# A change to a kernel

A Trainium2 kernel in raw Bass. Each change is traced through the code before it is run; then its result is given, and at the end why.

## The inputs

From the reference program:

~~~python
kernel_name = 'mk_seq_postln_d1_jaxref_r4_a90ee1'
~~~

The reference program's inputs, by name, type and shape:

~~~text
L0_attn_x: float32 [1, 4096, 512]
L0_attn_Wq: float32 [2048, 512]
L0_attn_Wk: float32 [512, 512]
L0_attn_Wv: float32 [512, 512]
L0_attn_Wo: float32 [512, 2048]
L0_ffn_SU_ug: float32 [512]
L0_ffn_SU_dp: float32 [2048]
L0_ffn_Wscale_ug: float32 [4096]
L0_ffn_Wscale_dp: float32 [512]
L0_ffn_W_up: float32 [2048, 512]
L0_ffn_W_gate: float32 [2048, 512]
L0_ffn_W_down: float32 [512, 2048]
~~~

## The kernel

This version passes the check below. Parts that the changes do not touch are left out, as marked.

~~~python
from contextlib import ExitStack
import numpy as np
import concourse.bass as bass
from concourse import mybir
F32 = mybir.dt.float32
F32R = mybir.dt.float32r
ALU = mybir.AluOpType
ACT = mybir.ActivationFunctionType
AX_X = mybir.AxisListType.X
P = 128
T = 4096
D = 512
DC = D // P
H, KV, HD = 16, 4, 128
G = H // KV
MT = 512
NM = T // MT
CH = 128
NCH = MT // CH
# ... lines 20 to 22 left out
def f32(ap):
    return ap.bitcast(F32)
# ... lines 25 to 46 left out
NT = 3
XS = 3
NR = KV * (G + 1)
# ... lines 50 to 62 left out
def slot_free(e, m):
    r = e[1] * (G + 1) + e[2]
    back = NT if r >= NR % NT else NR % NT
    tile, last = divmod(r - back, NR)
# ... lines 67 to 70 left out
def phase_a(nc, xT, wq, wk, wv, cosT, sinT, consts, wd, sd, wsd, num_d, den_d, wd_d):
    ctx = ExitStack()
    with ctx:
        def sb(name, shape, dt=F32, c=ctx):
            return c.enter_context(nc.sbuf_tensor(name, shape, dt))
        def sem(name):
            return ctx.enter_context(nc.semaphore(name))
# ... lines 78 to 91 left out
        pst = ctx.enter_context(nc.psum_tensor("pst", [P, KV * HD], F32))
        w_in = [sem(f"w_in{i}") for i in range(6)]
        c_in, w_hi, zeroed = sem("c_in"), sem("w_hi"), sem("zeroed")
# ... lines 95 to 98 left out
        passed = sem("passed_a")
# ... lines 100 to 116 left out
        with pro:
            NS, NQ, QC = 3, 4, D // 4
            stage = sb("stage", [P, NS, 2048], F32, pro)
# ... lines 120 to 129 left out
            w_lo = [pro.enter_context(nc.semaphore(f"w_lo{i}")) for i in range(NS)]
            had_in, sd_in, had_ready, sd_ready, f_bf, f_hi, f_lo, f_mm, f_w, f_out, state_zero = (
                pro.enter_context(nc.semaphore(n)) for n in
# ... lines 133 to 143 left out
            def flat(a):
                return a.rearrange("p b n -> p (b n)")
# ... lines 146 to 149 left out
            def _(sp):
# ... lines 151 to 154 left out
                def load_weights(i):
                    if i >= NS:
                        sp.wait_ge(w_lo[i % NS], i // NS)
                    sp.dma_start(stage[:, i % NS, :], parts[i][0]).then_inc(w_in[i], 16)
# ... lines 159 to 220 left out
            def _(dve):
                def butterflies(q):
                    dve.wait_ge(f_in[q % 2], 16 * (q // 2) + 16)
                    src, dst = fa[q % 2], fb
                    for k, h in enumerate((1, 2)):
                        i = src[:].rearrange("p (a b c) n -> p b a (c n)", b=2, c=h)
                        o = dst[:].rearrange("p (a b c) n -> p b a (c n)", b=2, c=h)
                        if q or k:
                            dve.wait_ge(f_bf, 4 * q + 2 * k)
                        nc.vector.tensor_tensor(o[:, 0], i[:, 0], i[:, 1], ALU.add).then_inc(f_bf, 1)
                        nc.vector.tensor_tensor(o[:, 1], i[:, 0], i[:, 1], ALU.subtract).then_inc(f_bf, 1)
                        src, dst = dst, src
                def scale(q):
# ... lines 234 to 255 left out
            def _(pe):
# ... lines 257 to 260 left out
                for q in range(NQ):
                    pe.wait_ge(f_lo, q + 1)
                    for o in range(4):
# ... lines 264 to 267 left out
                        for i in range(4):
                            w = hadn if bin(o & i).count("1") % 2 else hadp
                            for f in (fh[q % 2], fl[q % 2]):
                                last = nc.tensor.matmul(pf[k % 6][:, :], w[:, :], flat(f[:, 4 * i:4 * i + 4]), start=(n == 0),
# ... lines 272 to 297 left out
        def _(pe):
            def body(m, events):
                for kind, g, c, d in events:
# ... lines 301 to 307 left out
                    if kind == "J":
                        wh, wl = (wkh[:, g], wkl[:, g]) if c == 0 else (wqh[:, G * g + c - 1], wql[:, G * g + c - 1])
                        k = 0
                        for b in range(DC):
                            if (g, c) == (0, 0):
                                pe.wait_ge(xt_ready, m * DC + (d * DC + b + 1))
                            for w, x in ((wh, xh), (wh, xl), (wl, xh)):
                                last = nc.tensor.matmul(bank[:, :], w[:, b, :], x[:, b, :], start=(k == 0), stop=(k == 11))
                                k += 1
                        last.then_inc(job_done, 1)
                    elif kind == "V":
                        tok = slice(g * CH, (g + 1) * CH)
                        k = 0
                        for b in range(DC):
                            for x, w in ((xh, wvh), (xh, wvl), (xl, wvh)):
                                last = nc.tensor.matmul(bank[:, :], x[:, b, tok], w[:, b, :], start=(k == 0), stop=(k == 11))
                                k += 1
                        last.then_inc(job_done, 1)
                    elif kind == "T":
                        pe.wait_ge(f_done, rope_number((kind, g, 0, d), m) + 1)
                        for q in range(NCH):
                            last = nc.tensor.transpose(bank[:, q * CH:(q + 1) * CH], Kf[:, q * CH:(q + 1) * CH], ident[:, :])
                        last.then_inc(job_done, 1)
                    elif kind == "C":
# ... lines 332 to 334 left out
                        for k, (a, b) in enumerate(((qh, qh), (qh, ql), (ql, qh))):
                            last = nc.tensor.matmul(out, a[:, 0, tok], b[:, 1:, tok], start=(k == 0), stop=(k == 2))
                        last.then_inc(sc_done, 1)
                    elif kind == "U":
# ... lines 339 to 347 left out
                        for k, (a, b) in enumerate(((Sh, qh), (Sh, ql), (Sl, qh))):
                            last = nc.tensor.matmul(num, a[:, :], b[:, 1:, tok], start=False, stop=(k == 2))
# ... lines 350 to 353 left out
                        for k, (a, b) in enumerate(((kh, Vh), (kh, Vl), (kl, Vh))):
                            last = nc.tensor.matmul(pst[:, hd], a[:, c, :], b[:, c, hd], start=False, stop=(k == 2),
                                                    skip_group_check=True)
                        last.then_inc(unit_done, 1)
                    elif kind == "D":
# ... lines 359 to 366 left out
        def _(act):
            def body(m, events):
                for e in events:
# ... lines 370 to 374 left out
                    if kind == "S":
# ... lines 376 to 379 left out
                        nc.scalar.activation(tb[s][0:64, :], bank[64:128, :], ACT.Copy)
                        nc.scalar.activation(tb[s][64:128, :], bank[0:64, :], ACT.Copy).then_inc(shifted, 1)
# ... lines 382 to 386 left out
                    elif kind == "L":
                        src = Kf if c == 0 else tb[(g * (G + 1) + c) % NT]
                        act.wait_ge(f_done, rope_number(e, m) + 1)
                        nc.scalar.activation(Qh[g % 2][:, c, :], src[:, :], ACT.Copy).then_inc(hi_done, 1)
                    elif kind == "W":
                        if not is_start(m):
                            act.wait_ge(unit_done, m * NU + ((KV - 1) * NCH + g + 3))
                        nc.scalar.activation(Vh[:, g, :], bank[:, :], ACT.Copy).then_inc(v_hi, 1)
                    elif kind == "K":
                        nc.scalar.activation(Kth[g % 2][:].rearrange("p c e -> p (c e)"), bank[:, :],
                                             ACT.Copy).then_inc(t_hi, 1)
                    elif kind == "P":
                        act.wait_ge(product, product_number(e, m) + 1)
                        act.wait_ge(d_done, product_number(e, m) + 1)
                        nc.scalar.activation(Ph[:, :], ta[(g * (G + 1) + c) % NT][:, :], ACT.Copy).then_inc(p_hi, 1)
                    elif kind == "X":
# ... lines 403 to 405 left out
                        nc.scalar.activation(xh[:, g, :], xst[:, g % XS, :], ACT.Copy).then_inc(x_hi, 1)
                    elif kind == "A":
                        act.wait_ge(sc_done, m * NU + u + 1)
                        act.wait_ge(unit_done, m * NU + u + 1)
                        nc.scalar.activation(Ah[u % 2][:].rearrange("p h t -> p (h t)"), psc[u % 2][:, :],
                                             ACT.Copy).then_inc(a_hi, 1)
                    elif kind == "N":
                        gn = ((u + 1) % NU) // NCH
                        act.wait_ge(unit_done, m * NU + u + 3)
                        nc.scalar.activation(Sh[:, :], pst[:, gn * HD:(gn + 1) * HD], ACT.Copy).then_inc(s_hi, 1)
            bodies(act, body)
        @block.vector
        def _(dve):
            def body(m, events):
                for e in events:
# ... lines 421 to 425 left out
                    if kind == "S":
# ... lines 427 to 429 left out
                        nc.vector.tensor_tensor(ta[s][:, :], bank[:, :], cosb[:, :], ALU.mult).then_inc(bank_free, 1)
                    elif kind == "R":
                        dve.wait_ge(sin_done, rope_number(e, m) + 1)
                        dve.wait_ge(bank_free, job_number("J", g, c, m, d) + 3)
                        nc.vector.tensor_tensor(ta[s][:, :], ta[s][:, :], tb[s][:, :], ALU.add).then_inc(rot_done, 1)
                    elif kind == "E":
                        dve.wait_ge(relu_done, rope_number(e, m) + 1)
                        dst = Kf if c == 0 else tb[s]
                        nc.vector.scalar_tensor_tensor(out=dst[:, :], in0=tb[s][:, :], scalar=1.0, in1=ta[s][:, :],
                                                       op0=ALU.min, op1=ALU.add).then_inc(f_done, 1)
                        dve.wait_ge(f_done, rope_number(e, m) + 1)
                        if c == 0:
                            z = m * KV + (d * KV + g + 1)
                            nc.vector.tensor_tensor_scan(zc[:, :], Kf[:, :], Kf[:, :], carry[:, g:g + 1], ALU.add,
# ... lines 444 to 446 left out
                        else:
                            dve.wait_ge(z_scan, m * KV + (d * KV + g + 1))
                            nc.vector.tensor_tensor(ta[s][:, :], tb[s][:, :], zc[:, :], ALU.mult).then_inc(product, 1)
                    elif kind == "W":
                        dve.wait_ge(v_hi, m * NCH + (NCH + g + 1))
                        nc.vector.tensor_tensor(Vl[:, g, :], bank[:, :], f32(Vh[:, g, :]),
                                                ALU.subtract).then_inc(bank_free, 1)
                    elif kind == "K":
                        z = m * KV + (d * KV + g + 1)
                        dve.wait_ge(t_hi, z)
                        nc.vector.tensor_tensor(Ktl[g % 2][:].rearrange("p c e -> p (c e)"), bank[:, :],
                                                f32(Kth[g % 2][:].rearrange("p c e -> p (c e)")),
                                                ALU.subtract).then_inc(bank_free, 1)
                    elif kind == "X":
                        dve.wait_ge(x_hi, m * DC + (DC + g + 1))
                        nc.vector.tensor_tensor(xl[:, g, :], xst[:, g % XS, :], f32(xh[:, g, :]),
                                                ALU.subtract).then_inc(xt_ready, 1)
                    elif kind == "A":
                        dve.wait_ge(a_hi, m * NU + u + 1)
                        nc.vector.tensor_tensor(Al[u % 2][:].rearrange("p h t -> p (h t)"), psc[u % 2][:, :],
                                                f32(Ah[u % 2][:].rearrange("p h t -> p (h t)")),
                                                ALU.subtract).then_inc(sc_free, 1)
                    elif kind == "N":
                        gn = ((u + 1) % NU) // NCH
                        dve.wait_ge(s_hi, m * NU + u + 1)
                        nc.vector.tensor_tensor(Sl[:, :], pst[:, gn * HD:(gn + 1) * HD], f32(Sh[:, :]),
                                                ALU.subtract).then_inc(s_lo, 1)
# ... lines 474 to 478 left out
                    elif kind == "Y":
                        dve.wait_ge(d_done, m * H + (d * H + (g + 1) * G + 1))
# ... lines 481 to 484 left out
        def _(pool):
            def body(m, events):
                for e in events:
                    kind, g, c, d = e
                    s = (g * (G + 1) + c) % NT
                    if kind == "S":
# ... lines 491 to 493 left out
                        nc.gpsimd.tensor_tensor(tb[s][:, :], tb[s][:, :], sinb[:, :], ALU.mult).then_inc(sin_done, 1)
                    elif kind == "L":
                        src = Kf if c == 0 else tb[s]
                        pool.wait_ge(hi_done, rope_number(e, m) + 1)
                        nc.gpsimd.tensor_tensor(Ql[g % 2][:, c, :], src[:, :], f32(Qh[g % 2][:, c, :]),
                                                ALU.subtract).then_inc(lo_done, 1)
                    elif kind == "P":
                        pool.wait_ge(p_hi, product_number(e, m) + 1)
                        nc.gpsimd.tensor_tensor(Pl[:, :], ta[s][:, :], f32(Ph[:, :]), ALU.subtract).then_inc(p_lo, 1)
                    elif kind == "A":
                        u = g * NCH + c
                        pool.wait_ge(sc_free, m * NU + u + 3)
                        nc.gpsimd.sem_inc(passed, 1)
                        for a in (Ah[u % 2], Al[u % 2]):
                            ins = nc.gpsimd.affine_select(out=a[:, :, :], in_=a[:, :, :], compare_op=ALU.is_ge, fill=0.0,
                                                          base=0, pattern=[[0, G], [1, CH]], channel_multiplier=-1)
# ... lines 510 to 512 left out
        def _(sp):
            def load_x(m, blocks, ahead, nxt):
                for c in blocks:
                    sp.wait_ge(xt_ready, m * DC + (DC + ahead))
                    sp.dma_start(xst[:, c % XS, :], xT[(m + nxt) % NM, :, c, :]).then_inc(xst_in[c], 16)
            def body(m, events):
                last = isinstance(m, int)
                for u in range(NU):
                    g, c = divmod(u, NCH)
                    if u == 10 and not last:
                        load_x(m, range(XS, DC), DC - XS, 1)
                        sp.wait_ge(sin_done, m * NR + NR)
                        sp.wait_ge(bank_free, job_number("J", KV - 1, G, m, 0) + 3)
                        sp.dma_start(cosb[:, :], cosT[:, bass.ts(m + 1, MT)]).then_inc(cs_in, 16)
                        sp.dma_start(sinb[:, :], sinT[:, bass.ts(m + 1, MT)]).then_inc(cs_in, 16)
                    if u == 12 and not last:
                        load_x(m, range(XS), DC, 2)
                    sp.wait_ge(num_free, m * NU + u + 3)
                    sp.dma_start(num_d[m * NCH + c, :, g * G:(g + 1) * G, :], no[u % 2][:, :, :]).then_inc(num_out[u % 2], 16)
                    if c == 0:
                        chunks = slice(m * NCH, (m + 1) * NCH) if last else bass.ds(m * NCH, NCH)
                        sp.wait_ge(den_free, m * KV + (g + 2))
                        sp.dma_start(den_d[chunks, g * G:(g + 1) * G, :].rearrange("c h t -> h c t"),
                                     dn[:, :].rearrange("h (c t) -> h c t", c=NCH)).then_inc(den_out, 16)
            load_x(-1, range(XS, DC), DC - XS, 1)
            load_x(-1, range(XS), DC, 2)
            with sp.Fori(0, NM - 1) as m:
                body(m, EVENTS)
            body(NM - 1, EVENTS)
            sp.wait_ge(num_out[0], NM * NU * 8 + 16)
            sp.wait_ge(num_out[1], NM * NU * 8 + 16)
            sp.wait_ge(den_out, NM * KV * 16 + 16)
            for c in range(XS):
                sp.wait_ge(xst_in[c], 16 * (NM + 1))
def phase_b(nc, x, wo, su, consts, num_d, den_d, rden_d, x1_d, x2_d):
    ctx = ExitStack()
    NC = T // CH
    WP = 4
    with ctx:
        def sb(name, shape, dt=F32):
            return ctx.enter_context(nc.sbuf_tensor(name, shape, dt))
        def sem(name):
            return ctx.enter_context(nc.semaphore(name))
        woh, wol = sb("woh", [P, H, D], F32R), sb("wol", [P, H, D], F32R)
# ... lines 557 to 563 stand in the diff
        ol = [sb(f"ol{i}", [P, H, CH], F32R) for i in range(2)]
        x1 = [sb(f"x1{i}", [P, D]) for i in range(2)]
        stats, mv, ve, rstd = sb("stats", [P, 6]), sb("mv", [P, 2]), sb("ve", [P, 1]), sb("rstd", [P, 1])
        xs, xb, xc = sb("xs", [P, DC, MT]), sb("xb", [P, DC, MT]), sb("xc", [P, DC, MT])
        xsh, xsl = sb("xsh", [P, DC, MT], F32R), sb("xsl", [P, DC, MT], F32R)
        x2 = sb("x2", [P, DC, MT])
        suc = sb("suc", [P, DC])
        identb, had, hadr = sb("identb", [P, P]), sb("had", [P, P]), sb("hadr", [P, P], F32R)
        neghalf = sb("neghalf", [P, 1])
        py = [ctx.enter_context(nc.psum_tensor(f"py{i}", [P, D], F32)) for i in range(2)]
        pt = [ctx.enter_context(nc.psum_tensor(f"pt{i}", [P, DC, CH], F32)) for i in range(2)]
        ph = [ctx.enter_context(nc.psum_tensor(f"ph{i}", [P, MT], F32)) for i in range(DC)]
        x_v = x.rearrange("(n p) d -> n p d", p=CH)
        x1_v = x1_d.rearrange("(n p) d -> n p d", p=CH)
        passed, passed_pool = sem("passed_b"), sem("passed_b_pool")
# ... lines 579 to 587 stand in the diff
        y_done = sem("y_done")
        r_done = sem("r_done")
        ln_step, rstd_done, x1_ready = sem("ln_step"), sem("rstd_done"), sem("x1_ready")
        x1_out = [sem("x1_out0"), sem("x1_out1")]
        tr_done = sem("tr_done")
        tr_free = sem("tr_free")
        bf_step, xs_hi = sem("bf_step"), sem("xs_hi")
        xs_lo = sem("xs_lo")
        had_done = sem("had_done")
        had_free = sem("had_free")
# ... lines 598 to 766 stand in the diff
            nc.vector.reciprocal(da[:, :], da[:, :]).then_inc(d_step, 1)
            dve.wait_ge(had_in, 16)
            nc.vector.tensor_copy(hadr[:, :], had[:, :]).then_inc(had_ready, 1)
# ... lines 770 to 860 stand in the diff
        def sb(name, shape, dt=F32, c=ctx):
            return c.enter_context(nc.sbuf_tensor(name, shape, dt))
        def sem(name):
            return ctx.enter_context(nc.semaphore(name))
        wgh, wgl = sb("wgh", [P, FB, DC, P], F32R), sb("wgl", [P, FB, DC, P], F32R)
        wuh, wul = sb("wuh", [P, FB, DC, P], F32R), sb("wul", [P, FB, DC, P], F32R)
        wdf = sb("wdf", [P, FB, D])
        NS = 4
        stage = sb("stage_c", [P, NS, DC * P])
        x2st = sb("x2st", [P, DC, MT])
        x2h, x2l = sb("x2h", [P, DC, MT], F32R), sb("x2l", [P, DC, MT], F32R)
        sg, su2 = sb("sg", [P, FB]), sb("su2", [P, FB])
        neghalf = sb("neghalfc", [P, 1])
        pgu = [ctx.enter_context(nc.psum_tensor(f"pgu{i}", [P, MT], F32)) for i in range(4)]
        pyc = [ctx.enter_context(nc.psum_tensor(f"pyc{i}", [P, D], F32)) for i in range(NCH)]
        x1_v = x1_d.rearrange("(n p) d -> n p d", p=CH)
        out_v = out.rearrange("(n p) d -> n p d", p=CH)
        parts = [[a[:, f].rearrange("p c n -> p (c n)") for a in w] for f in range(FB) for w in ((wg, wgh, wgl), (wu, wuh, wul))]
        w_in = [sem(f"wc_in{i}") for i in range(NS)]
        wd_in = [sem(f"wd_in{i}") for i in range(4)]
        w_hi, w_lo, sc_in, sc_step = sem("wc_hi"), sem("wc_lo"), sem("scale_in"), sem("scale_step")
        passed, set_up = sem("passed_c"), sem("set_up_c")
        x2_in = [sem(f"x2_in{i}") for i in range(DC)]
        x2_hi, x2_lo = sem("x2_hi"), sem("x2_lo")
        gu_done = sem("gu_done")
        gu_free = sem("gu_free")
        tanh_done, h_hi = sem("tanh_done"), sem("h_hi")
        h_lo = sem("h_lo")
        wd_hi, wd_lo = sem("wd_hi"), sem("wd_lo")
        d_done = sem("down_done")
        yb_done = sem("yb_done")
        y_free = sem("y_free")
        lnc_step, rc_done, o_ready = sem("lnc_step"), sem("rc_done"), sem("o_ready")
        x1_in = [sem(f"x1_in{i}") for i in range(NCH)]
        o_out = [sem(f"o_out{i}") for i in range(NCH)]
        wdh, wdl = [sb(f"wdh{i}", [P, D], F32R) for i in range(2)], [sb(f"wdl{i}", [P, D], F32R) for i in range(2)]
        th = [sb(f"th{i}", [P, MT]) for i in range(2)]
        hh, hl = [sb(f"hh{i}", [P, MT], F32R) for i in range(2)], [sb(f"hl{i}", [P, MT], F32R) for i in range(2)]
        x1r = [sb(f"x1r{i}", [P, D]) for i in range(NCH)]
# ... lines 900 to 902 left out
        def _(pe):
            def project(f, up, m, first):
# ... lines 905 to 911 left out
                for c in range(DC):
                    if f == 0 and not up:
                        pe.wait_ge(x2_lo, m * DC + c + 1)
                    for w, x in ((wh, x2h), (wh, x2l), (wl, x2h)):
                        last = nc.tensor.matmul(bank[:, :], w[:, f, c, :], x[:, c, :], start=(k == 0), stop=(k == 11))
                        k += 1
                last.then_inc(gu_done, 1)
            def down(f, m):
# ... lines 920 to 922 left out
                for t in range(NCH):
                    if f == 0:
                        pe.wait_ge(y_free, m * NCH + t + 1)
                    tok = slice(t * CH, (t + 1) * CH)
                    for k, (a, b) in enumerate(((hh, wdh), (hh, wdl), (hl, wdh))):
                        last = nc.tensor.matmul(pyc[t][:, :], a[s][:, tok], b[s][:, :], start=(f == 0 and k == 0),
                                                stop=(f == FB - 1 and k == 2))
                    if f == FB - 1 and t < NCH - 1:
                        last.then_inc(yb_done, 1)
                if f == FB - 1:
                    last.then_inc(yb_done, 1)
                else:
                    last.then_inc(d_done, 1)
# ... lines 936 to 945 left out
            with pe.Fori(1, NM) as m:
                tile(m, False)
            down(FB - 1, NM - 1)
        def used_before(eng, m, f):
            if f >= 2:
                eng.wait_ge(d_done, m * (FB - 1) + f - 1 + 2)
            elif f == 0:
                eng.wait_ge(d_done, m * (FB - 1) + 2)
            else:
                eng.wait_ge(yb_done, m * NCH)
        @block.scalar
        def _(act):
            def weights_hi(f):
                for i in (2 * f, 2 * f + 1):
                    act.wait_ge(w_in[i % NS], 16 * (i // NS + 1))
                    nc.scalar.activation(parts[i][1], stage[:, i % NS, :], ACT.Copy).then_inc(w_hi, 1)
            def tile(m, first):
                for f in range(FB):
                    s = f % 2
                    n = m * 2 * FB + 2 * f
                    if first and f + 1 < FB:
                        weights_hi(f + 1)
                    act.wait_ge(gu_done, n + 1)
                    act.wait_ge(h_lo, m * FB + f + 1)
                    nc.scalar.activation(th[s][:, :], pgu[2 * s][:, :], ACT.Tanh, scale=sg[:, f:f + 1]).then_inc(tanh_done, 1)
# ... lines 971 to 974 left out
                    nc.scalar.activation(wdh[s][:, :], wdf[:, f, :], ACT.Copy).then_inc(wd_hi, 1)
                    if f == FB - 1:
                        for c in range(DC):
                            act.wait_ge(x2_in[c], m * 16 + 32)
                            act.wait_ge(gu_done, m * 2 * FB + 2 * FB)
                            nc.scalar.activation(x2h[:, c, :], x2st[:, c, :], ACT.Copy).then_inc(x2_hi, 1)
                    act.wait_ge(gu_free, n + 2 + 4)
                    nc.scalar.activation(hh[s][:, :], th[s][:, :], ACT.Copy).then_inc(h_hi, 1)
            weights_hi(0)
            for c in range(DC):
                act.wait_ge(x2_in[c], 16)
                nc.scalar.activation(x2h[:, c, :], x2st[:, c, :], ACT.Copy).then_inc(x2_hi, 1)
            act.wait_ge(sc_step, 2)
            tile(0, True)
            with act.Fori(1, NM) as m:
                tile(m, False)
        @block.vector
        def _(dve):
            def weights_lo(f):
                for i in (2 * f, 2 * f + 1):
                    dve.wait_ge(w_hi, i + 1)
                    nc.vector.tensor_tensor(parts[i][2], stage[:, i % NS, :], f32(parts[i][1]), ALU.subtract).then_inc(w_lo, 1)
            def residual(m, t):
# ... lines 998 to 1000 left out
                nc.vector.tensor_tensor(x1r[t][:, :], pyc[t][:, :], x1r[t][:, :], ALU.add).then_inc(y_free, 1)
            def norm(m, t):
                n = m * NCH + t
                dve.wait_ge(y_free, n + 1 + 4)
                nc.vector.bn_stats(stats[:, :], x1r[t][:, :]).then_inc(lnc_step, 1)
                dve.wait_ge(lnc_step, n * 3 + 1)
                nc.vector.sem_inc(passed, 1)
                nc.vector.bn_aggr(mv[:, :], stats[:, :]).then_inc(lnc_step, 1)
                dve.wait_ge(lnc_step, n * 3 + 2)
                nc.vector.tensor_scalar_add(ve[:, :], mv[:, 1:2], EPS).then_inc(lnc_step, 1)
                dve.wait_ge(rc_done, n + 1)
                nc.vector.tensor_scalar(x1r[t][:, :], x1r[t][:, :], mv[:, 0:1], rstd[:, 0:1], ALU.subtract,
                                        ALU.mult).then_inc(o_ready, 1)
            def tile(m, first):
                for f in range(FB):
# ... lines 1016 to 1020 left out
                    nc.vector.scalar_tensor_tensor(out=th[s][:, :], in0=th[s][:, :], scalar=1.0, in1=pgu[2 * s][:, :],
                                                   op0=ALU.add, op1=ALU.mult).then_inc(gu_free, 1)
                    dve.wait_ge(wd_hi, m * FB + f + 1)
                    nc.vector.tensor_tensor(wdl[s][:, :], wdf[:, f, :], f32(wdh[s][:, :]), ALU.subtract).then_inc(wd_lo, 1)
# ... lines 1025 to 1029 left out
                    nc.vector.scalar_tensor_tensor(out=th[s][:, :], in0=pgu[2 * s + 1][:, :], scalar=su2[:, f:f + 1],
                                                   in1=th[s][:, :], op0=ALU.mult, op1=ALU.mult).then_inc(gu_free, 1)
                    if f == FB - 1:
                        for c in range(DC):
                            dve.wait_ge(x2_hi, m * DC + c + DC + 1)
                            nc.vector.tensor_tensor(x2l[:, c, :], x2st[:, c, :], f32(x2h[:, c, :]),
                                                    ALU.subtract).then_inc(x2_lo, 1)
                    dve.wait_ge(h_hi, m * FB + f + 1)
                    nc.vector.tensor_tensor(hl[s][:, :], th[s][:, :], f32(hh[s][:, :]), ALU.subtract).then_inc(h_lo, 1)
                    if f < NCH and not first:
                        norm(m - 1, f)
# ... lines 1041 to 1043 left out
            nc.vector.tensor_tensor(su2[:, :], su2[:, :], sg[:, :], ALU.mult).then_inc(sc_step, 1)
            dve.wait_ge(sc_step, 2)
            weights_lo(0)
            for c in range(DC):
                dve.wait_ge(x2_hi, c + 1)
                nc.vector.tensor_tensor(x2l[:, c, :], x2st[:, c, :], f32(x2h[:, c, :]), ALU.subtract).then_inc(x2_lo, 1)
            tile(0, True)
            with dve.Fori(1, NM) as m:
                tile(m, False)
            for t in range(NCH):
                residual(NM - 1, t)
                norm(NM - 1, t)
        @block.gpsimd
        def _(pool):
            for s, ahead in ((gu_free, 4), (h_lo, 2), (d_done, 2), (y_free, 4)):
                nc.gpsimd.sem_inc(s, ahead)
            nc.gpsimd.memset(neghalf[:], -0.5).then_inc(set_up, 1)
            pool.wait_ge(set_up, 1)
            with pool.Fori(0, NM) as m:
                for t in range(NCH):
                    pool.wait_ge(lnc_step, m * (3 * NCH) + 3 * t + 3)
                    nc.gpsimd.tensor_tensor(rstd[:, :], ve[:, :], neghalf[:, :], ALU.pow).then_inc(rc_done, 1)
        @block.sync
        def _(sp):
            def load_weights(f):
                for i in (2 * f, 2 * f + 1):
                    if i >= NS:
                        sp.wait_ge(w_lo, i - NS + 1)
                    sp.dma_start(stage[:, i % NS, :], (wu if i % 2 else wg)[:, f].rearrange("p c n -> p (c n)"))\
                        .then_inc(w_in[i % NS], 16)
# ... lines 1074 to 1113 left out
def kernel(L0_attn_x, L0_attn_Wq, L0_attn_Wk, L0_attn_Wv, L0_attn_Wo, L0_ffn_SU_ug, L0_ffn_SU_dp,
# ... lines 1115 to 1155 left out
    num_d = scratch("num_scratch", [T // CH, P, H, CH])
    den_d = scratch("den_scratch", [T // CH, H, CH])
    rden_d = scratch("rden_scratch", [T // CH, H * CH])
    x1_d = scratch("x1_scratch", [T, D])
    x2_d = scratch("x2_scratch", [NM, P, DC, MT])
# ... lines 1161 to 1167 left out
~~~

## The check

Each version is built for the chip and then run in the instruction-level simulator with its race detector on. The run must end, and the outputs must be finite and agree with the reference within bounds. A version can fail by a data race, a semaphore race, a deadlock, NaN or inf, wrong values, a read of memory that it has not written, or a refusal by the build. The simulator fills memory that was never written with NaN and refuses most reads of bytes that still belong to an earlier tile. The race detector takes semaphore waits and drains, with what follows from them, as order. Queue order serves between TensorE's matmuls and transposes, except in the row-tile case below; on another engine it does not order a compute instruction's write after an earlier compute instruction's read, whatever the distance. It also counts as data races, when nothing orders them, two engines on one PSUM bank and 32-partition quadrant, reads included; two matmuls from different row tiles of one tiling mode into one bank and quadrant; and two Pool instructions in which different Q7 cores both read or both write the same 16 partitions, the cores being counted from each operand's start partition. A wait on an engine's compute instruction covers its earlier compute instructions. Most reads of SBUF or PSUM bytes last written under another tensor's name are refused, padding included.

## Change 1, to the kernel above

~~~diff
--- before.py
+++ after.py
@@ -557,7 +557,7 @@
         stage = [sb(f"stage_b{i}", [P, H // WP, D]) for i in range(2)]
         da = sb("da", [P, T * H // P])
         nt = [sb(f"nt{i}", [P, H, CH]) for i in range(2)]
-        rrow = [sb(f"rrow{i}", [1, H * CH]) for i in range(2)]
+        rrow = sb("rrow", [P, H * CH])
         rb = [sb(f"rb{i}", [P, H * CH]) for i in range(2)]
         xr = [sb(f"xr{i}", [P, D]) for i in range(2)]
         oh = [sb(f"oh{i}", [P, H, CH], F32R) for i in range(2)]
@@ -579,9 +579,9 @@
         w_in = [sem("wo_in0"), sem("wo_in1")]
         id_in, had_in, su_in, had_ready = sem("id_in"), sem("had_in"), sem("su_in"), sem("had_ready")
         w_hi, w_lo = sem("wo_hi"), sem("wo_lo")
-        d_in, d_step, d_out = sem("d_in"), sem("d_step"), sem("d_out")
+        d_in, d_step, d_out, half_set = sem("d_in"), sem("d_step"), sem("d_out"), sem("half_set")
         nt_in = [sem("nt_in0"), sem("nt_in1")]
-        row_in = [sem("row_in0"), sem("row_in1")]
+        row_in = [sem(f"row_in{i}") for i in range(NCH)]
         xr_in = [sem("xr_in0"), sem("xr_in1")]
         rb_done = sem("rb_done")
         o_done, o_hi, o_lo = sem("o_done"), sem("o_hi"), sem("o_lo")
@@ -598,169 +598,158 @@
         x2_out = sem("x2_out")
         def heads(a, i):
             return a[:, i * (H // WP):(i + 1) * (H // WP)].rearrange("p h n -> p (h n)")
-        def columns_lo(eng, ops, m1):
-            eng.wait_ge(xs_hi, m1)
-            ops.tensor_tensor(xsl[:].rearrange("p c t -> p (c t)"), xc[:].rearrange("p c t -> p (c t)"),
-                              f32(xsh[:].rearrange("p c t -> p (c t)")), ALU.subtract).then_inc(xs_lo, 1)
-        def load_numerators(sp, n, s):
-            row = rden_d[n:n + 1, :] if isinstance(n, int) else rden_d[bass.ds(n, 1), :]
-            sp.dma_start(rrow[s][:, :], row).then_inc(row_in[s], 16)
-            sp.dma_start(nt[s][:, :, :], num_d[n]).then_inc(nt_in[s], 16)
+        def flat(a):
+            return a.rearrange("p c t -> p (c t)")
         block = ctx.enter_context(nc.Block())
-        def before(m, j, k):
-            return (j - k) % NCH, m * NCH + j - k
+        def steps(eng, step):
+            for j in range(NCH):
+                step(0, j, j)
+            with eng.Fori(1, NM - 1) as m:
+                for j in range(NCH):
+                    step(m, j, NCH + j)
+            for j in range(NCH):
+                step(NM - 1, j, NC - NCH + j)
         @block.tensor
         def _(pe):
-            def transposes(jp, n):
-                s = jp % 2
+            def transposes(s, n, at):
                 pe.wait_ge(x1_ready, n + 1)
-                pe.wait_ge(tr_free, n + 1)
+                if at >= 2:
+                    pe.wait_ge(tr_free, n - 1)
                 for c in range(DC):
                     last = nc.tensor.transpose(pt[s][:, c, :], x1[s][:, c * P:(c + 1) * P], identb[:, :])
                 last.then_inc(tr_done, 1)
-            def transform(m1):
-                pe.wait_ge(xs_lo, m1 + 1)
-                pe.wait_ge(had_free, m1 * DC)
+            def transform(mt, first):
+                pe.wait_ge(xs_lo, mt + 1)
+                if not first:
+                    pe.wait_ge(had_free, mt * DC)
                 for c in range(DC):
                     nc.tensor.matmul(ph[c][:, :], hadr[:, :], xsh[:, c, :], start=True, stop=False)
                     last = nc.tensor.matmul(ph[c][:, :], hadr[:, :], xsl[:, c, :], start=False, stop=True)
                     last.then_inc(had_done, 1)
-            def step(m, j, first):
+            def step(m, j, at):
                 n = m * NCH + j
                 s = j % 2
                 pe.wait_ge(o_lo, n + 1)
-                pe.wait_ge(r_done, n + 1)
+                if at >= 2:
+                    pe.wait_ge(r_done, n - 1)
                 k = 0
                 for h in range(H):
-                    if first and j == 0 and h % (H // WP) == 0:
+                    if at == 0 and h % (H // WP) == 0:
                         pe.wait_ge(w_lo, h // (H // WP) + 1)
                     for a, b in ((oh, woh), (oh, wol), (ol, woh)):
                         last = nc.tensor.matmul(py[s][:, :], a[s][:, h, :], b[:, h, :], start=(k == 0), stop=(k == 3 * H - 1))
                         k += 1
-                    if h == 11:
-                        if j or not first:
-                            transposes(*before(m, j, 1))
-                        if j == 2 and not first:
-                            transform(m)
+                    if h == 9 and at >= 1:
+                        transposes(1 - s, n - 1, at - 1)
+                    if h == 12 and j == 3 and at >= NCH:
+                        transform(m - 1, False)
                 last.then_inc(y_done, 1)
             pe.wait_ge(id_in, 16)
             pe.wait_ge(had_ready, 1)
-            for j in range(NCH):
-                step(0, j, True)
-            with pe.Fori(1, NM) as m:
-                for j in range(NCH):
-                    step(m, j, False)
-            transposes(NCH - 1, NC - 1)
-            transform(NM)
+            steps(pe, step)
+            transposes(1, NC - 1, NC - 1)
+            transform(NM - 1, False)
         @block.scalar
         def _(act):
-            def columns(jp, n, stage1):
-                s = jp % 2
+            def weights_hi(i):
+                act.wait_ge(w_in[i % 2], 16 * (i // 2) + 16)
+                nc.scalar.activation(heads(woh, i), flat(stage[i % 2][:]), ACT.Copy).then_inc(w_hi, 1)
+            def upper(s, n, at):
+                act.wait_ge(o_done, n + 1)
+                if at >= 2:
+                    act.wait_ge(y_done, n - 1)
+                nc.scalar.activation(flat(oh[s][:]), flat(nt[s][:]), ACT.Copy).then_inc(o_hi, 1)
+            def columns(s, j, n, stage1):
                 act.wait_ge(tr_done, n + 1)
                 if stage1 is not None:
                     act.wait_ge(bf_step, stage1)
                 for c in range(DC):
-                    last = nc.scalar.activation(xs[:, c, jp * CH:(jp + 1) * CH], pt[s][:, c, :], ACT.Copy,
+                    last = nc.scalar.activation(xs[:, c, j * CH:(j + 1) * CH], pt[s][:, c, :], ACT.Copy,
                                                 scale=suc[:, c:c + 1])
                 last.then_inc(tr_free, 1)
-            def split(m1):
-                act.wait_ge(bf_step, m1 * 4)
-                act.wait_ge(had_free, m1 * DC)
-                nc.scalar.activation(xsh[:].rearrange("p c t -> p (c t)"), xc[:].rearrange("p c t -> p (c t)"),
-                                     ACT.Copy).then_inc(xs_hi, 1)
-            def write_x2(m1, mt):
-                act.wait_ge(x2_out, m1 * 16)
+            def split(mt):
+                act.wait_ge(bf_step, mt * 4 + 4)
+                act.wait_ge(had_done, mt * DC)
+                nc.scalar.activation(flat(xsh[:]), flat(xc[:]), ACT.Copy).then_inc(xs_hi, 1)
+            def evict(mt):
+                act.wait_ge(x2_out, mt * 16)
                 for c in range(DC):
-                    act.wait_ge(had_done, m1 * DC - DC + c + 1)
-                    last = nc.scalar.activation(x2[:, c, :], ph[c][:, :], ACT.Copy, scale=float(D) ** -0.5)
-                    last.then_inc(had_free, 1)
-                act.wait_ge(had_free, m1 * DC + DC)
-                act.dma_start(x2_d[mt], x2[:, :, :]).then_inc(x2_out, 16)
-            def weights_hi(i):
-                act.wait_ge(w_in[i % 2], 16 * (i // 2) + 16)
-                nc.scalar.activation(heads(woh, i), stage[i % 2][:].rearrange("p h n -> p (h n)"), ACT.Copy).then_inc(w_hi, 1)
-            def step(m, j, first):
+                    act.wait_ge(had_done, mt * DC + c + 1)
+                    nc.scalar.activation(x2[:, c, :], ph[c][:, :], ACT.Copy, scale=float(D) ** -0.5).then_inc(had_free, 1)
+            def step(m, j, at):
                 n = m * NCH + j
                 s = j % 2
-                act.wait_ge(o_done, n + 1)
-                act.wait_ge(y_done, n + 1)
-                nc.scalar.activation(oh[s][:].rearrange("p h t -> p (h t)"), nt[s][:].rearrange("p h t -> p (h t)"),
-                                     ACT.Copy).then_inc(o_hi, 1)
-                if j == 2 and not first:
-                    split(m)
-                if j >= 2 or not first:
-                    columns(*before(m, j, 2), m * 4 - 2 if j == 2 and not first else None)
-                if j == 3 and not first:
-                    write_x2(m, m - 1)
+                if at + 1 < NC:
+                    upper(1 - s, n + 1, at + 1)
+                if at >= 1:
+                    columns(1 - s, (j - 1) % NCH, n - 1, m * 4 - 2 if j == 1 and at >= NCH else None)
+                if j == 2 and at >= NCH:
+                    split(m - 1)
+                if j == 3 and at >= NCH:
+                    evict(m - 1)
             for i in range(WP):
                 weights_hi(i)
                 if i == 1:
-                    step(0, 0, True)
+                    upper(0, 0, 0)
             act.wait_ge(su_in, 16)
-            for j in range(1, NCH):
-                step(0, j, True)
-            with act.Fori(1, NM) as m:
-                for j in range(NCH):
-                    step(m, j, False)
-            for k in (2, 1):
-                columns(NCH - k, NC - k, None)
-            split(NM)
-            write_x2(NM, NM - 1)
-            act.wait_ge(x2_out, 16 * NM + 16)
+            steps(act, step)
+            columns(1, NCH - 1, NC - 1, None)
+            split(NM - 1)
+            evict(NM - 1)
         @block.vector
         def _(dve):
-            def norm(jp, n, m_of_n):
-                s = jp % 2
-                dve.wait_ge(y_done, n + 3)
-                dve.wait_ge(x1_out[s], m_of_n * 32 + (jp // 2) * 16)
-                dve.wait_ge(xr_in[s], m_of_n * 32 + (jp // 2) * 16 + 16)
+            def sums(s, n, half, at):
+                dve.wait_ge(y_done, n + 1)
+                if at >= 2:
+                    dve.wait_ge(tr_done, n - 1)
+                    dve.wait_ge(x1_out[s], half * 16)
+                dve.wait_ge(xr_in[s], half * 16 + 16)
                 nc.vector.tensor_tensor(x1[s][:, :], py[s][:, :], xr[s][:, :], ALU.add).then_inc(r_done, 1)
-                dve.wait_ge(r_done, n + 3)
+                dve.wait_ge(r_done, n + 1)
                 nc.vector.bn_stats(stats[:, :], x1[s][:, :]).then_inc(ln_step, 1)
                 dve.wait_ge(ln_step, n * 3 + 1)
                 nc.vector.sem_inc(passed, 1)
                 nc.vector.bn_aggr(mv[:, :], stats[:, :]).then_inc(ln_step, 1)
                 dve.wait_ge(ln_step, n * 3 + 2)
                 nc.vector.tensor_scalar_add(ve[:, :], mv[:, 1:2], EPS).then_inc(ln_step, 1)
+            def norm(s, n):
                 dve.wait_ge(rstd_done, n + 1)
                 nc.vector.tensor_scalar(x1[s][:, :], x1[s][:, :], mv[:, 0:1], rstd[:, 0:1], ALU.subtract,
                                         ALU.mult).then_inc(x1_ready, 1)
-            def butterflies(m1):
-                dve.wait_ge(tr_free, m1 * NCH + 2)
-                base = m1 * 4 - 4
-                for k, (src, dst, v) in enumerate(((xs, xb, "p (a b) t -> p b a t"), (xb, xc, "p (b a) t -> p b a t"))):
-                    i, o = src[:].rearrange(v, b=2), dst[:].rearrange(v, b=2)
-                    if k:
-                        dve.wait_ge(bf_step, base + 2)
-                        dve.wait_ge(xs_lo, m1)
-                    nc.vector.tensor_tensor(o[:, 0], i[:, 0], i[:, 1], ALU.add).then_inc(bf_step, 1)
-                    nc.vector.tensor_tensor(o[:, 1], i[:, 0], i[:, 1], ALU.subtract).then_inc(bf_step, 1)
+            def butterflies(mt, k):
+                if k == 0:
+                    dve.wait_ge(tr_free, mt * NCH + NCH)
+                else:
+                    dve.wait_ge(bf_step, mt * 4 + 2)
+                    dve.wait_ge(xs_lo, mt)
+                src, dst, v = ((xs, xb, "p (a b) t -> p b a t"), (xb, xc, "p (b a) t -> p b a t"))[k]
+                i, o = src[:].rearrange(v, b=2), dst[:].rearrange(v, b=2)
+                nc.vector.tensor_tensor(o[:, 0], i[:, 0], i[:, 1], ALU.add).then_inc(bf_step, 1)
+                nc.vector.tensor_tensor(o[:, 1], i[:, 0], i[:, 1], ALU.subtract).then_inc(bf_step, 1)
             def weights_lo(i):
                 dve.wait_ge(w_hi, i + 1)
-                nc.vector.tensor_tensor(heads(wol, i), stage[i % 2][:].rearrange("p h n -> p (h n)"), f32(heads(woh, i)),
+                nc.vector.tensor_tensor(heads(wol, i), flat(stage[i % 2][:]), f32(heads(woh, i)),
                                         ALU.subtract).then_inc(w_lo, 1)
-            def divide(m, j):
+            def divide(s, n, half):
+                dve.wait_ge(nt_in[s], half * 16 + 16)
+                dve.wait_ge(rb_done, n + 1)
+                nc.vector.tensor_tensor(flat(nt[s][:]), flat(nt[s][:]), rb[s][:, :], ALU.mult).then_inc(o_done, 1)
+            def lower(s, n):
+                dve.wait_ge(o_hi, n + 1)
+                nc.vector.tensor_tensor(flat(ol[s][:]), flat(nt[s][:]), f32(flat(oh[s][:])), ALU.subtract).then_inc(o_lo, 1)
+            def step(m, j, at):
                 n = m * NCH + j
                 s = j % 2
-                dve.wait_ge(nt_in[s], m * 32 + (j // 2) * 16 + 16)
-                dve.wait_ge(rb_done, n + 1)
-                nc.vector.tensor_tensor(nt[s][:].rearrange("p h t -> p (h t)"), nt[s][:].rearrange("p h t -> p (h t)"),
-                                        rb[s][:, :], ALU.mult).then_inc(o_done, 1)
-            def lower_part(m, j):
-                n = m * NCH + j
-                s = j % 2
-                dve.wait_ge(o_hi, n + 1)
-                nc.vector.tensor_tensor(ol[s][:].rearrange("p h t -> p (h t)"), nt[s][:].rearrange("p h t -> p (h t)"),
-                                        f32(oh[s][:].rearrange("p h t -> p (h t)")), ALU.subtract).then_inc(o_lo, 1)
-            def step(m, j, first):
-                if j != 2 or first:
-                    divide(m, j)
-                if j >= 2 or not first:
-                    norm(*before(m, j, 2), m if j >= 2 else m - 1)
-                lower_part(m, j)
-                if j == 1 and not first:
-                    divide(m, 2)
-                    butterflies(m)
+                if at >= 1:
+                    sums(1 - s, n - 1, m * 2 + (j - 1) // 2, at - 1)
+                if at + 1 < NC:
+                    lower(1 - s, n + 1)
+                if at >= 1:
+                    norm(1 - s, n - 1)
+                if at + 2 < NC:
+                    divide(s, n + 2, m * 2 + j // 2 + 1)
+                if j in (1, 2) and at >= NCH:
+                    butterflies(m - 1, j - 1)
             dve.wait_ge(d_in, 16)
             nc.vector.tensor_scalar_add(da[:, :], da[:, :], 1e-6).then_inc(d_step, 1)
             dve.wait_ge(d_step, 1)
@@ -770,91 +759,107 @@
             for i in range(WP):
                 weights_lo(i)
                 if i == 1:
-                    step(0, 0, True)
-            for j in range(1, NCH):
-                step(0, j, True)
-            with dve.Fori(1, NM) as m:
-                for j in range(NCH):
-                    step(m, j, False)
-            for k in (2, 1):
-                norm(NCH - k, NC - k, NM - 1)
-            butterflies(NM)
-            columns_lo(dve, nc.vector, NM)
+                    divide(0, 0, 0)
+                    lower(0, 0)
+                    divide(1, 1, 0)
+            steps(dve, step)
+            sums(1, NC - 1, NC // 2 - 1, NC - 1)
+            norm(1, NC - 1)
+            butterflies(NM - 1, 0)
+            butterflies(NM - 1, 1)
         @block.gpsimd
         def _(pool):
-            def inverse_root(n):
+            def inverse_root(n, rows):
+                pool.wait_ge(rb_done, rows)
                 pool.wait_ge(ln_step, n * 3 + 3)
                 nc.gpsimd.tensor_tensor(rstd[:, :], ve[:, :], neghalf[:, :], ALU.pow).then_inc(rstd_done, 1)
-            def factors(m, j, first):
+            def factors(mj, j, n, at):
+                pool.wait_ge(row_in[j], mj * 16 + 16)
+                if at >= 2:
+                    pool.wait_ge(o_done, n - 1)
+                if at >= NCH:
+                    pool.wait_ge(rstd_done, n - 3)
+                if j == 2 and at >= 2 * NCH:
+                    pool.wait_ge(xs_lo, (n - 2 - NCH) // NCH if isinstance(n, int) else mj - 1)
+                if at >= 1:
+                    pool.wait_ge(rb_done, n)
+                nc.gpsimd.sem_inc(passed_pool, 1)
+                nc.gpsimd.partition_broadcast(rb[j % 2][:, :], rrow[32 * j:32 * j + 1, :]).then_inc(rb_done, 1)
+            def columns_lo(mt):
+                pool.wait_ge(xs_hi, mt + 1)
+                if not isinstance(mt, int) or mt > 0:
+                    pool.wait_ge(had_done, mt * DC)
+                nc.gpsimd.tensor_tensor(flat(xsl[:]), flat(xc[:]), f32(flat(xsh[:])), ALU.subtract).then_inc(xs_lo, 1)
+            def step(m, j, at):
                 n = m * NCH + j
-                s = j % 2
-                pool.wait_ge(row_in[s], m * 32 + (j // 2) * 16 + 16)
-                if j >= 2 or not first:
-                    pool.wait_ge(o_done, n - 1)
-                nc.gpsimd.sem_inc(passed_pool, 1)
-                nc.gpsimd.partition_broadcast(rb[s][:, :], rrow[s][:, :]).then_inc(rb_done, 1)
-            def step(m, j, first):
-                if j != 3:
-                    factors(m, j, first)
-                if j >= 2 or not first:
-                    inverse_root(before(m, j, 2)[1])
-                if j == 2:
-                    factors(m, 3, first)
-                if j == 2 and not first:
-                    columns_lo(pool, nc.gpsimd, m)
-            for s, ahead in ((y_done, 2), (r_done, 2), (tr_free, 2), (had_free, DC), (xs_lo, 1), (x2_out, 16)):
-                nc.gpsimd.sem_inc(s, ahead)
-            nc.gpsimd.memset(neghalf[:], -0.5).then_inc(passed_pool, 1)
-            pool.wait_ge(passed_pool, 1)
-            for j in range(NCH):
-                step(0, j, True)
-            with pool.Fori(1, NM) as m:
-                for j in range(NCH):
-                    step(m, j, False)
-            for k in (2, 1):
-                inverse_root(NC - k)
+                if at >= 1:
+                    inverse_root(n - 1, n + 3 if at + 3 < NC else NC)
+                if j == 3 and at >= NCH:
+                    columns_lo(m - 1)
+                if at + 3 < NC:
+                    factors(m if j == 0 else m + 1, (j + 3) % NCH, n + 3, at + 3)
+            nc.gpsimd.memset(neghalf[:], -0.5).then_inc(half_set, 1)
+            pool.wait_ge(half_set, 1)
+            for n in range(3):
+                factors(0, n, n, n)
+            steps(pool, step)
+            inverse_root(NC - 1, NC)
+            columns_lo(NM - 1)
         @block.sync
         def _(sp):
             def load_weights(i):
                 sp.dma_start(stage[i % 2][:, :, :], wo[:, i * (H // WP):(i + 1) * (H // WP)]).then_inc(w_in[i % 2], 16)
-            def write_x1(jp, n):
-                sp.wait_ge(x1_ready, n + 1)
-                sp.dma_start(x1_v[n], x1[jp % 2][:, :]).then_inc(x1_out[jp % 2], 16)
-            def step(m, j, first):
+            def load_row(j, n):
+                row = rden_d[n:n + 1, :] if isinstance(n, int) else rden_d[bass.ds(n, 1), :]
+                sp.dma_start(rrow[32 * j:32 * j + 1, :], row).then_inc(row_in[j], 16)
+            def load_numerators(s, n):
+                sp.dma_start(nt[s][:, :, :], num_d[n]).then_inc(nt_in[s], 16)
+            def step(m, j, at):
                 n = m * NCH + j
                 s = j % 2
-                sp.wait_ge(o_lo, n + 1)
-                load_numerators(sp, (n + 2) % NC, s)
-                if j >= 2 or not first:
-                    sp.wait_ge(r_done, n + 1)
-                sp.dma_start(xr[s][:, :], x_v[n]).then_inc(xr_in[s], 16)
-                if j >= 2 or not first:
-                    write_x1(*before(m, j, 2))
+                if at + 4 < NC:
+                    sp.wait_ge(rb_done, n + 1)
+                    load_row(j, n + 4)
+                if at + 3 < NC:
+                    sp.wait_ge(o_lo, n + 2)
+                    load_numerators(1 - s, n + 3)
+                if at >= 1:
+                    if at + 1 < NC:
+                        sp.wait_ge(r_done, n)
+                        sp.dma_start(xr[1 - s][:, :], x_v[n + 1]).then_inc(xr_in[1 - s], 16)
+                    sp.wait_ge(x1_ready, n)
+                    sp.dma_start(x1_v[n - 1], x1[1 - s][:, :]).then_inc(x1_out[1 - s], 16)
+                if j == 3 and at >= NCH:
+                    sp.wait_ge(had_free, m * DC)
+                    sp.dma_start(x2_d[m - 1], x2[:, :, :]).then_inc(x2_out, 16)
             sp.dma_start(da[:, :], den_d.rearrange("n h t -> (n h t)").rearrange("(p q) -> p q", p=P)).then_inc(d_in, 16)
+            load_numerators(0, 0)
             load_weights(0)
             sp.wait_ge(d_step, 2)
             sp.dma_start(rden_d.rearrange("n k -> (n k)").rearrange("(p q) -> p q", p=P), da[:, :]).then_inc(d_out, 16)
             sp.dma_start(identb[:, :], consts[:, 0:P]).then_inc(id_in, 16)
             sp.dma_start(had[:, :], consts[:, P:2 * P]).then_inc(had_in, 16)
             sp.dma_start(suc[:, :], su).then_inc(su_in, 16)
+            load_weights(1)
             sp.wait_ge(d_out, 16)
-            load_numerators(sp, 0, 0)
-            load_weights(1)
-            load_numerators(sp, 1, 1)
+            for n in range(NCH):
+                load_row(n, n)
+            load_numerators(1, 1)
             for i in range(2, WP):
                 sp.wait_ge(w_lo, i - 1)
                 load_weights(i)
-            for j in range(NCH):
-                step(0, j, True)
-            with sp.Fori(1, NM) as m:
-                for j in range(NCH):
-                    step(m, j, False)
-            for k in (2, 1):
-                write_x1(NCH - k, NC - k)
+            for n in range(2):
+                sp.dma_start(xr[n][:, :], x_v[n]).then_inc(xr_in[n], 16)
+            sp.wait_ge(o_lo, 1)
+            load_numerators(0, 2)
+            steps(sp, step)
+            sp.wait_ge(x1_ready, NC)
+            sp.dma_start(x1_v[NC - 1], x1[1][:, :]).then_inc(x1_out[1], 16)
+            sp.wait_ge(had_free, NM * DC)
+            sp.dma_start(x2_d[NM - 1], x2[:, :, :]).then_inc(x2_out, 16)
             for s in range(2):
                 sp.wait_ge(x1_out[s], NM * 32)
-                sp.wait_ge(nt_in[s], NM * 32 + 16)
-                sp.wait_ge(row_in[s], NM * 32 + 16)
+            sp.wait_ge(x2_out, 16 * NM)
 def phase_c(nc, wg, wu, wsg, wsu, wd_d, x1_d, x2_d, out):
     ctx = ExitStack()
     with ctx:
~~~

### Trace

**1. Hunks in order.**
- `rrow` goes from two `[1, 2048]` tensors to one `[P, 2048]`.
- `half_set` is new, and `row_in` grows to `NCH` semaphores.
- `columns_lo`, `load_numerators` and `before` go. `flat` and `steps` come in: steps 0-3 static, m = 1..6 looped, steps 28-31 static.
- PE: transposes of n-1 at `h == 9`, transform at `h == 12` of j = 3.
- ACT: `upper` runs one step ahead, then columns, split, evict; the x2 store leaves ACT.
- DVE: `sums`, `lower`, `norm`, `divide`, `butterflies` in a new order.
- Pool: factors run three ahead, `columns_lo` sits at j = 3, and the seeding `sem_inc`s go.
- SP: rows four ahead, numerators three ahead, plus the x2 store.

**2. Space.** Two `rrow` slots took 16 KiB per partition, since a one-row tensor reserves its bytes on all partitions. Now it is 8 KiB, so the use shrinks. The PSUM tensors are unchanged: 2 `py`, 2 `pt`, 4 `ph`, eight banks.

**3. Rows.** `load_row(n, n)` for n = 0..3 follows `sp.wait_ge(d_out, 16)`, so DRAM `rden_d` has landed. Step n then waits `rb_done >= n+1` and loads row n+4 into partition 32j. Step 0 gives row 4; step 27 gives row 31. `row_in[j]` gets one DMA per tile, and factors waits for `mj*16 + 16`. For factor 9 in step 6 (m = 1, j = 2), mj = 2, j = 1, value 48: the third load. The next increment follows that broadcast, so no wait can be met by a mixture. Partitions other than 0/32/64/96 of `rrow` stay unwritten; the printed operand is `rrow[32 * j:32 * j + 1, :]`, one row that was written.

**4. Could differently mapped Pool cores collide?** A broadcast source starting at 32j counts core 0 there, while `inverse_root` has core 2j on the same partitions. The Trainium skill's GPSIMD page says consecutive Pool instructions are no barrier between cores. Step n has `inverse_root(n-1, n+3)`, which waits `rb_done >= n+3`; factors(n+2) in step n-1 supplies exactly that. At step 29 the value is 32, from factors(31) in step 28. Then factors(n+3) waits `rstd_done >= n`, from the inverse root just issued, and `rb_done >= n+3`. At j = 3, `columns_lo(m-1)` comes between; the following factor has j = 2 and waits `xs_lo >= mj-1 = m`, which that instruction supplies. Step 3 has no `columns_lo` and its factor has at = 6, so it skips the wait rightly. The memset is covered by `half_set`.

**5. Prologue cycle?** DVE does `weights_lo(0)`, `weights_lo(1)`, then `divide(0)` with `nt_in[0] >= 16` and `rb_done >= 1`. SP loads numerators 0 first, weights 1 before the `d_out` wait, then the rows and numerators 1, all before it waits on `w_lo`. ACT issues `upper(0)` after `weights_hi(1)`, so `lower(0)` gets `o_hi = 1`. `divide(1)` gives `o_done = 2`. SP needs `w_lo` 1 and 2 for weights 2 and 3, both already given. It then waits `o_lo >= 1` and loads numerators 2. No cycle here.

**6. Numerators, nt/oh/ol.** SP step n waits `o_lo >= n+2` and loads n+3 into `nt[1-s]`, last read by `upper(n+1)` and `lower(n+1)`. `divide(s, n+2, m*2 + j//2 + 1)`: for n = 5, item 7 has half 3 and `nt_in[1] >= 64`; loads 1, 3, 5, 7 make 64. `upper(n+1)` waits `y_done >= n`, the end of PE's read of `oh[1-s]`, and `o_done >= n+2`, which follows the older `lower(n-1)`. `lower(n+1)` follows `sums(n-1)`, whose `y_done >= n` frees `ol[1-s]`.

**7. Seeds gone: counts of x1.** `sums(n)` waits `y_done >= n+1`; with no seed, step n leaves n+1. PE's `r_done >= n-1` means sums(n-2) has freed `py[s]`. `tr_done >= n-1` and `x1_out[s] >= half*16` free x1. For n-1 = 4m-1 the half is 2m-1, correct through floor division. Final `x1_out` is 16 stores × 16 = 256 = `NM * 32`. `xr` for n+1 is loaded after `r_done >= n`; items 0 and 1 come from the prologue.

**8. Same-engine WAR on `mv`: does bn_aggr(n) overwrite while norm(n-1) reads?** `sums(n)` first waits `y_done >= n+1`. PE step n ran transposes(n-1), after `x1_ready >= n`, before its last matmul, so that norm has finished. The same chain frees `rstd` for Pool. `stats` and `ve` are freed through the `rstd_done` wait.

**9. Transform pipeline, m = 1.** ACT step 4 gives `tr_free = 4`; DVE step 5 runs butterflies(0,0), so `bf_step = 2`. ACT step 5 waits for that 2 before rewriting xs. DVE step 6 runs k = 1 and `bf_step` is 4, so ACT's split in step 6 proceeds to `xs_hi = 1`. Pool step 7 makes `xs_lo = 1`, PE step 7 transforms, ACT evicts, and SP waits `had_free >= 4` and stores. Rewriting `xb`: butterflies(mt,0) waits on `tr_free`, whose ACT increment follows split(mt-1) and its `bf_step` wait. Rewriting `xc`: `xs_lo >= mt`. Rewriting `xsh`: `had_done >= mt*DC`, plus Pool's read through `bf_step`. Rewriting `xsl`: Pool's `had_done` wait. `x2`: `x2_out >= mt*16`.

**10. Steady cycle, step n.** DVE sums(n-1) needs PE n-1. `lower(n+1)` needs ACT `upper(n+1)`, issued before `columns`. `norm(n-1)` needs Pool's inverse root. PE n then reaches `h == 9`. At j = 3, PE's transform needs Pool step n and ACT split of step n-1; ACT's evict comes after its upper. SP's `had_free` wait follows this step's row and numerator loads. DVE step n needs numerators from SP n-1 and `xr` from n-2. The order is acyclic.

**11. Tail.** `divide(31)` is in step 29. PE's transposes(31) need `tr_free >= 30`; columns(31) gives 32; butterflies(7,·) give `bf_step = 32`; `split(7)` has `had_done >= 28`; `evict(7)` has `x2_out >= 112`, seven stores, of tiles 0-6. SP ends on 128 and 256. Loop waits whose value is 0 at m = 1 are simply met.

**12. Weighing.** No fault was found. The riskiest new access is the broadcast from partitions 32, 64 and 96; the Trainium skill does not say whether that source may start there. Its core ordering is closed by `pool.wait_ge(rb_done, rows)` and the `rstd_done`/`xs_lo` waits. The forecast is a pass, with a residue on that operand.

Verdict before the run: it passes the check (chance of passing: 80 in 100).

### Result

The version passed the check.

## Why change 1 passed

A near version failed with a data race:

~~~text
RaceCondition: Serialization hazard (Pool instruction with Q7 core 0 reading SBUF partitions 96-111 then Pool instruction with Q7 core 6 reading SBUF partitions 96-111): the earlier instruction is Pool instruction #737 and engine Pool is only synchronized with Pool instructions through #736 when the current instruction issues; two Q7 cores both reading, or both writing, the same 16 SBUF partitions at the same time can corrupt data and hang the Pool engine (seen on trn2 hardware). Make the Pool engine wait for the earlier instruction's completion before it issues the current one.
Earlier instruction:
[cut]
~~~

From that version to this one (the hunks that bear on the fault; 6 others are left out):

~~~diff
--- before.py
+++ after.py
@@ -770,5 +770,6 @@
         @block.gpsimd
         def _(pool):
-            def inverse_root(n):
+            def inverse_root(n, rows):
+                pool.wait_ge(rb_done, rows)
                 pool.wait_ge(ln_step, n * 3 + 3)
                 nc.gpsimd.tensor_tensor(rstd[:, :], ve[:, :], neghalf[:, :], ALU.pow).then_inc(rstd_done, 1)
@@ -777,4 +778,11 @@
                 if at >= 2:
                     pool.wait_ge(o_done, n - 1)
+                if at >= NCH:
+                    pool.wait_ge(rstd_done, n - 3)
+                if j == 2 and at >= 2 * NCH:
+                    pool.wait_ge(xs_lo, (n - 2 - NCH) // NCH if isinstance(n, int) else mj - 1)
+                if at >= 1:
+                    pool.wait_ge(rb_done, n)
+                nc.gpsimd.sem_inc(passed_pool, 1)
                 nc.gpsimd.partition_broadcast(rb[j % 2][:, :], rrow[32 * j:32 * j + 1, :]).then_inc(rb_done, 1)
             def columns_lo(mt):
@@ -786,5 +794,5 @@
                 n = m * NCH + j
                 if at >= 1:
-                    inverse_root(n - 1)
+                    inverse_root(n - 1, n + 3 if at + 3 < NC else NC)
                 if j == 3 and at >= NCH:
                     columns_lo(m - 1)
@@ -796,5 +804,5 @@
                 factors(0, n, n, n)
             steps(pool, step)
-            inverse_root(NC - 1)
+            inverse_root(NC - 1, NC)
             columns_lo(NM - 1)
         @block.sync
~~~

The place most likely to break is Pool's broadcast from one row of `rrow`. For j = 3 the source is `rrow[96:97]`, so core 0 reads partitions 96-111. `inverse_root` starts at partition 0, where core 6 reads those same partitions.

The near version issued `factors` for j = 3 and opened the next step with `inverse_root`, whose only wait was on `ln_step`. Nothing made Pool wait for the broadcast. The message reports core 0, then core 6, on 96-111, with Pool synchronized only through #736 while the earlier instruction is #737. The later instruction is likely `inverse_root`, the next Pool compute after that broadcast; the message does not name it.

The passing version adds `pool.wait_ge(rb_done, rows)`. Step n waits for n+3, which `factors` of item n+2 in step n-1 supplies; from step 29 on the value is 32.

In the other direction, `pool.wait_ge(rstd_done, n - 3)` covers the inverse root. `pool.wait_ge(xs_lo, ...)` at j = 2 covers `columns_lo`: in step 7 it waits for 1, which `columns_lo(0)` gives.

The deciding rule is in the stated check and the message: two Q7 cores may not both read the same 16 partitions unordered. The GPSIMD page adds that consecutive Pool instructions are no barrier between cores.

The trace in hindsight. The forecast was right. Step 4 decided it: it counted cores from the operand's start partition, found core 0 against core 2j, and closed both directions with the `rb_done`, `rstd_done` and `xs_lo` waits. The near version's message confirms that hazard for j = 3, core 6.

Recounted and holding: 48 on `row_in[1]` for item 9, 64 on `nt_in[1]` for item 7, half 2m-1, `bf_step` 32, `x2_out` 112, and the final 128 and 256.

Step 12 left open whether the broadcast source may start at partition 32, 64 or 96. The build and simulator accepted it; its behaviour on a chip is not run. No step rested on a left-out line.

To carry over. When a Pool operand is moved to a nonzero start partition, recount its Q7 cores from that start and check, in both directions, that Pool has a wait on completion or an explicit drain between it and each Pool instruction in which a different core also reads (for an output, also writes) the same 16 partitions.
